# A change to a kernel

A Trainium2 kernel in raw Bass. Each change is traced through the code before it is run; then its result is given, and at the end why.

## The inputs

The reference program's inputs, by name, type and shape:

~~~text
x: float32 [128, 64, 128]
ctx_1024: float32 [128, 64, 128]
cond_1024: float32 [128, 128]
L0_xcond_Wq: float32 [128, 128]
L0_xcond_bq: float32 [128]
L0_xcond_Wkv: float32 [128, 256]
L0_xcond_bkv: float32 [256]
L0_xcond_Wp: float32 [128, 128]
L0_xcond_bp: float32 [128]
L0_xcond_Wss_q: float32 [128, 256]
L0_xcond_bss_q: float32 [256]
L0_xcond_Wss_kv: float32 [128, 256]
L0_xcond_bss_kv: float32 [256]
~~~

## The kernel

This version passes the check below. Parts that the changes do not touch are left out, as marked.

~~~python
import concourse.bass as bass
from concourse import mybir
from contextlib import ExitStack
def cross_attention_kernel(
    nc: bass.Bass,
    x: bass.AP,
    ctx_in: bass.AP,
    cond: bass.AP,
    Wq: bass.AP,
    bq: bass.AP,
    Wkv: bass.AP,
    bkv: bass.AP,
# ... lines 13 to 19 left out
):
# ... lines 21 to 25 left out
    B, L, H = x.shape
    NH = 16
    DH = H // NH
    EPS = 1e-5
    SCALE = float(DH) ** -0.5
    P = 128
    HP = NH // 2
    R = 2 * DH
    NP = 4
    GB = 2 * NP
    COLS = GB * L
    GROUPS = B // GB
    Q_TERMS = [0, 0, 0, 1, 1, 2]
    K_TERMS = [0, 1, 2, 0, 1, 0]
    TERMS = len(Q_TERMS)
    SROWS = TERMS * R
    AROWS = SROWS + 4
    NEWTON = 3
    LINKS = 4 + 3 * NEWTON
    MAGIC = 0x5F3759DF
    RING = 3
    LAG = 3
    VC = 32
    x_g = x.rearrange("(g n b) s h -> g (b s) n h", n=NP, b=2)
    c_g = ctx_in.rearrange("(g n b) s h -> g (b s) n h", n=NP, b=2)
    o_g = out.rearrange("(g n b) s h -> g (b s) n h", n=NP, b=2)
    ctx = ExitStack()
    with ctx:
# ... lines 54 to 60 left out
        wq_r = sb("wq_r", [P, H])
        wk_r = sb("wk_r", [P, H])
        wss = sb("wss", [P, 2, 2 * H])
        row_bss = sb("row_bss", [1, 2, 2 * H])
        row_bq = sb("row_bq", [1, H])
        row_bkv = sb("row_bkv", [1, 2 * H])
        row_bq_r = sb("row_bq_r", [1, H])
        row_bk_r = sb("row_bk_r", [1, H])
        bp_all = sb("bp_all", [P, H])
        ones_row = sb("ones_row", [1, P])
        ident = sb("ident", [P, P])
        ident_b = sb("ident_b", [P, P], bf16)
        head_ones = sb("head_ones", [2 * 64, GB, 2, L], bf16)
        cnd = sb("cnd", [P, H])
        sig = sb("sig", [P, H])
        sil = sb("sil", [P, H])
        silT = sb("silT", [P, B])
        ada = sb("ada", [P, 4, B])
        fb = sb("fb", [P, 3, B])
        X = sb("X", [P, RING, NP, H])
        C = sb("C", [P, RING, NP, H])
        XB = sb("XB", [P, RING, NP, H])
# ... lines 83 to 88 left out
        XN = sb("XN", [P, 2 * NP, H])
        xT = sb("xT", [P, COLS])
        cT = sb("cT", [P, COLS])
        qk = sb("qk", [P, 2, COLS])
        qk_res = sb("qk_res", [P, 2, COLS])
        parts = sb("parts", [P, 2, 3, COLS], bf16)
        kspread = sb("kspread", [P, 3, GB, 2, L], bf16)
        QS = [sb(f"QS{i}", [P, HP, COLS], bf16) for i in range(RING)]
        KS = [sb(f"KS{i}", [P, HP, GB, 2 * L], bf16) for i in range(RING)]
        VB = [sb(f"VB{i}", [P, GB, HP, VC]) for i in range(RING)]
        nmax = sb("nmax", [P, 2, HP, NP])
        nmax_b = sb("nmax_b", [P, 2, 2 * HP * NP], bf16)
        nmaxT = sb("nmaxT", [P, P], bf16)
        E = sb("E", [P, 2, COLS])
        U = sb("U", [P, 2, COLS])
        rden = sb("rden", [P, 2, NP * 4, 2])
        ON = sb("ON", [P, NP, 2, 4, 2, DH])
        OT = sb("OT", [P, COLS])
        Y = sb("Y", [P, NP, H])
        def bank(name):
# ... lines 109 to 116 stand in the diff
        ident_zero = sem("ident_zero")
        ident_ready = sem("ident_ready")
        ones_ready = sem("ones_ready")
        zeros_ready = sem("zeros_ready")
        kones_in = sem("kones_in")
# ... lines 122 to 124 left out
        silT_done = sem("silT_done")
        silT_ready = sem("silT_ready")
# ... lines 127 to 130 left out
        x_in, c_in, y_out, m_in = sem("x_in"), sem("c_in"), sem("y_out"), sem("m_in")
        q_in = [sem(f"q_in{i}") for i in range(3)]
        k_in = [sem(f"k_in{i}") for i in range(3)]
        bstat_ready, meanvar_ready = [sem("bstat_ready0"), sem("bstat_ready1")], sem("meanvar_ready")
        root = [sem(f"root{i}") for i in range(LINKS)]
        xn_ready, cn_ready, xb_ready = sem("xn_ready"), sem("cn_ready"), sem("xb_ready")
        s_done = [sem(f"s_done{j}") for j in range(HP)]
        max_done = [sem(f"max_done{j}") for j in range(HP)]
        nmax_hi, nmax_lo = sem("nmax_hi"), sem("nmax_lo")
        mT_done, mT_ready = sem("mT_done"), sem("mT_ready")
        xT_done, cT_done = sem("xT_done"), sem("cT_done")
        xT_ready, cT_ready = sem("xT_ready"), sem("cT_ready")
        q_done, k_done, v_done = sem("q_done"), sem("k_done"), sem("v_done")
        q_ready, k_ready, v_ready = sem("q_ready"), sem("k_ready"), sem("v_ready")
        hi_ready = [sem("q_hi"), sem("k_hi")]
        res_ready = [sem("q_res"), sem("k_res")]
        mid_ready = [sem("q_mid"), sem("k_mid")]
        lo_ready = [sem("q_lo"), sem("k_lo")]
        kspread_ready = [sem(f"kspread_ready{i}") for i in range(3)]
        st_done = [sem(f"st_done{j}") for j in range(HP)]
        exp_done = [sem(f"exp_done{j}") for j in range(HP)]
        pv_done = [sem(f"pv_done{j}") for j in range(HP)]
        u_ready = [sem("u_ready0"), sem("u_ready1")]
        ut_done = [sem("ut_done0"), sem("ut_done1")]
        rden_ready = [sem("rden_ready0"), sem("rden_ready1")]
        on_ready = [sem("on_ready0"), sem("on_ready1")]
# ... lines 157 to 171 stand in the diff
            return (t - 1, slot - LAG, 1) if slot >= LAG else (t - 2, slot - LAG + HP, 2)
        def valued(t, slot):
            return attended(t, slot - 1) if slot else (t - 2, HP - LAG - 1, 2)
        def by_batch(ap):
            return ap.rearrange("p (b s) -> p b s", b=GB)
        def per_batch(src, g):
            return src[:, bass.ds(g * GB, GB)].unsqueeze(2).to_broadcast([P, GB, L])
        def used_up(eng, i, part, t):
            if i == 0:
                eng.wait_ge(q_in[part], 16 * Q_TERMS.count(part) * (t + 1))
            else:
                eng.wait_ge(kspread_ready[part], t + 1)
        block = ctx.enter_context(nc.Block())
        @block.sync
        def _(sp):
            sp.dma_start(cnd[:, :], cond).then_inc(cond_in, 16)
            sp.dma_start(wss[:, 0, :], Wss_q).then_inc(w_in, 16)
            sp.dma_start(wss[:, 1, :], Wss_kv).then_inc(w_in, 16)
            sp.dma_start(row_bss[:, 0, :], bss_q.unsqueeze(0)).then_inc(w_in, 16)
            sp.dma_start(row_bss[:, 1, :], bss_kv.unsqueeze(0)).then_inc(w_in, 16)
            sp.dma_start(X[:, 0], x_g[0]).then_inc(x_in, 16)
            sp.dma_start(C[:, 0], c_g[0]).then_inc(c_in, 16)
            sp.dma_start(wq[:, :], Wq).then_inc(w_in, 16)
            sp.dma_start(wkv[:, :], Wkv).then_inc(w_in, 16)
            sp.dma_start(wp[:, :], Wp).then_inc(w_in, 16)
            sp.dma_start(row_bq[:, :], bq.unsqueeze(0)).then_inc(w_in, 16)
            sp.dma_start(row_bkv[:, :], bkv.unsqueeze(0)).then_inc(w_in, 16)
            sp.dma_start(bp_all[:, :], bp.partition_broadcast(P)).then_inc(w_in, 16)
            sp.wait_ge(ones_ready, 2)
            for i in range(RING):
# ... lines 202 to 216 stand in the diff
                    for part in range(3):
                        sp.wait_ge(kspread_ready[part], t + 2)
                        for term in range(TERMS):
# ... lines 220 to 225 stand in the diff
            sp.wait_ge(y_out, 16 * GROUPS)
            sp.wait_ge(kones_in, 16 * 4 * RING)
        @block.gpsimd
        def _(pool):
            nc.gpsimd.memset(ident[:, :], 0.0).then_inc(ident_zero, 1)
            nc.gpsimd.memset(ident_b[:, :], 0.0).then_inc(ident_zero, 1)
            pool.wait_ge(ident_zero, 2)
            for m in (ident, ident_b):
# ... lines 234 to 246 stand in the diff
                        nc.gpsimd.tensor_tensor(parts[:, i, 2, :], qk_res[:, i, :], parts[:, i, 1, :],
                                                ALU.subtract).then_inc(lo_ready[i], 1)
                    new = (ring + 1) % RING
                    if late:
                        pool.wait_ge(y_ready, t - 1)
                    nc.gpsimd.tensor_tensor(XB[:, new], X[:, new],
                                            bp_all[:, :].unsqueeze(1).to_broadcast([P, NP, H]),
                                            ALU.add).then_inc(xb_ready, 1)
            steps(pool, step)
        @block.scalar
        def _(act):
            act.wait_ge(cond_in, 16)
            nc.scalar.activation(sig[:, :], cnd[:, :], ACT.Exp, scale=-1.0).then_inc(cond_exp, 1)
            def normalise(g, ring, inputs, n0, ready):
                for n in range(NP):
                    ins = nc.scalar.activation(XN[:, n0 + n, :], inputs[:, ring, n, :], ACT.Identity,
                                               bias=shift[:, n0 + n:n0 + n + 1], scale=rstd[:, n0 + n:n0 + n + 1])
                ins.then_inc(ready, 1)
            def exp(g, j, prev):
                act.wait_ge(st_done[j], g + 1)
                if j >= 2:
                    act.wait_ge(pv_done[j - 2], g + 1)
                elif prev:
                    act.wait_ge(pv_done[j + 6], g)
                nc.scalar.activation(E[:, j % 2, :], T_ps[j % 2][:, :], ACT.Exp, scale=SCALE).then_inc(exp_done[j], 1)
            def unnormalised(g, half, prev):
# ... lines 273 to 289 stand in the diff
                        used_up(act, i, 0, t)
                    nc.scalar.activation(parts[:, i, 0, :], qk[:, i, :], ACT.Copy).then_inc(hi_ready[i], 1)
                def middle(i):
                    act.wait_ge(res_ready[i], t + 2)
                    if maxima:
                        used_up(act, i, 1, t)
                    nc.scalar.activation(parts[:, i, 1, :], qk_res[:, i, :], ACT.Copy).then_inc(mid_ready[i], 1)
                def exp_of_slot(slot):
# ... lines 298 to 342 stand in the diff
                            ins = nc.scalar.activation(
                                v_dst[64 * h2:64 * h2 + 64, :, b, :, h2 * DH:(h2 + 1) * DH],
# ... lines 345 to 361 stand in the diff
            nc.vector.memset(ones_row[:, :], 1.0).then_inc(ones_ready, 1)
            nc.vector.memset(head_ones[:, :, :, :].bitcast(fp32), 0.0).then_inc(cond_dve, 1)
            for v in VB:
                nc.vector.memset(v[:, :, :, :], 0.0).then_inc(cond_dve, 1)
            dve.wait_ge(cond_dve, 1 + RING)
            nc.vector.memset(head_ones[0:HP, :, 0, :], 1.0)
            nc.vector.memset(head_ones[64:64 + HP, :, 1, :], 1.0).then_inc(ones_ready, 1)
            for v in VB:
                nc.vector.memset(v[0:64, :, :, R:R + 1], 1.0)
                nc.vector.memset(v[64:128, :, :, R + 1:R + 2], 1.0).then_inc(cond_dve, 1)
            dve.wait_ge(cond_dve, 1 + 2 * RING)
            nc.vector.memset(kspread[:, :, :, :, :].bitcast(fp32), 0.0).then_inc(zeros_ready, 1)
            dve.wait_ge(w_in, 16 * N_W)
            for dst, src in ((wq_r, wq[:, :]), (wk_r, wkv[:, 0:H]), (row_bq_r, row_bq[:, :]),
                             (row_bk_r, row_bkv[:, 0:H])):
                ins = nc.vector.tensor_copy(dst[:, :].rearrange("i (r hp) -> i r hp", r=R),
                                            src.rearrange("i (hp r) -> i r hp", r=R))
# ... lines 379 to 381 left out
            dve.wait_ge(cond_dve, 2 + 2 * RING)
            nc.vector.reciprocal(sig[:, :], sig[:, :]).then_inc(cond_dve, 1)
# ... lines 384 to 396 stand in the diff
            def row_stats(g, ring, inputs, arrived, n0):
                dve.wait_ge(arrived, 16 * (g + 1))
                for n in range(NP):
                    ins = nc.vector.bn_stats(bstat[:, n0 + n, :], inputs[:, ring, n, :])
# ... lines 401 to 407 stand in the diff
                for n in range(2 * NP):
                    ins = nc.vector.bn_aggr(meanvar[:, n, :], bstat[:, n, :])
                ins.then_inc(meanvar_ready, 1)
            def root_link(g, i):
                i32 = mybir.dt.int32
                dve.wait_ge(meanvar_ready if i == 0 else root[i - 1], g + 1)
                if i == 0:
                    ins = nc.vector.tensor_scalar(var_eps[:, :], meanvar[:, :, 1], EPS, None, ALU.add)
                elif i == 1:
                    ins = nc.vector.tensor_scalar(newton[:, 0, :].bitcast(i32), var_eps[:, :].bitcast(i32), 1, None,
                                                  ALU.logical_shift_right)
                elif i == 2:
                    ins = nc.vector.tensor_scalar(rstd[:, :].bitcast(i32), newton[:, 0, :].bitcast(i32),
                                                  -1.0, float(MAGIC), ALU.mult, ALU.add)
                elif i == LINKS - 1:
                    ins = nc.vector.scalar_tensor_tensor(shift[:, :], meanvar[:, :, 0], -1.0, rstd[:, :],
                                                         ALU.mult, ALU.mult)
                elif i % 3 == 0:
                    ins = nc.vector.tensor_tensor(newton[:, 0, :], rstd[:, :], rstd[:, :], ALU.mult)
                elif i % 3 == 1:
                    ins = nc.vector.scalar_tensor_tensor(newton[:, 1, :], newton[:, 0, :], -0.5, var_eps[:, :],
                                                         ALU.mult, ALU.mult)
                else:
# ... lines 431 to 449 stand in the diff
                        dve.wait_ge(hi_ready[i], t + 1)
                        dve.wait_ge(res_ready[i], t + 1)
                    nc.vector.tensor_tensor(by_batch(qk[:, i, :]), by_batch(src[:, :]),
                                            per_batch(fb[:, i, :], t + 1), ALU.add).then_inc(ready, 1)
                def spread(part, ready):
                    dve.wait_ge(ready[1], t + 2)
                    if maxima:
                        dve.wait_ge(k_in[part], 16 * K_TERMS.count(part) * (t + 1))
                    for h2 in range(2):
                        p = slice(64 * h2, 64 * h2 + 64)
                        ins = nc.vector.tensor_copy(kspread[p, part, :, h2, :], by_batch(parts[p, 1, part, :]))
                    ins.then_inc(kspread_ready[part], 1)
                def maximum(j):
                    dve.wait_ge(s_done[j], t + 1)
                    if j == 0 and early:
                        dve.wait_ge(nmax_lo, t)
                    nc.vector.tensor_reduce(nmax[:, :, j, :].rearrange("p h n -> p n h"),
# ... lines 467 to 473 stand in the diff
                    if since(t, 3):
                        dve.wait_ge(ot_done, t - 2)
                    for h in range(2):
                        ins = nc.vector.tensor_tensor(
                            ON[:, :, half, :, h, :],
                            src[:, :, h * DH:(h + 1) * DH].rearrange("p (n j) d -> p n j d", n=NP),
# ... lines 480 to 549 stand in the diff
                        dve.wait_ge(mT_done, t)
                    flat = nmax[:, :, :, :].rearrange("p h j n -> p (h j n)")
                    nc.vector.tensor_copy(nmax_b[:, 0, :], flat).then_inc(nmax_hi, 1)
                    dve.wait_ge(nmax_hi, t + 1)
                    nc.vector.tensor_tensor(nmax_b[:, 1, :], flat, nmax_b[:, 0, :],
                                            ALU.subtract).then_inc(nmax_lo, 1)
                if late:
                    dve.wait_ge(yp_done, t - 1)
# ... lines 558 to 576 stand in the diff
            ins.then_inc(ada_done, 1)
            pe.wait_ge(ada_ready, 1)
# ... lines 579 to 585 stand in the diff
            pe.wait_ge(fb_ready, 1)
            def scores_k(g, ring, j, prev):
                if j >= 2:
                    pe.wait_ge(exp_done[j - 2], g + 1)
                elif prev:
                    pe.wait_ge(exp_done[j + 6], g)
                for b in range(GB):
                    ins = nc.tensor.matmul(T_ps[j % 2][:, b * L:(b + 1) * L], KS[ring][0:AROWS, j, b, :],
                                           QS[ring][0:AROWS, j, b * L:(b + 1) * L], start=True, stop=True)
# ... lines 595 to 608 stand in the diff
                    elif early:
                        pe.wait_ge(max_done[j + 6], t)
                    for b in range(2):
                        for n in range(NP):
                            c = (2 * n + b) * L
                            ins = nc.tensor.matmul(
                                S_ps[j % 2][64 * b:64 * b + 64, n * 2 * L:(n + 1) * 2 * L],
# ... lines 616 to 726 stand in the diff
_OUTS = [((128, 64, 128), 'float32')]
def kernel(**inputs):
# ... lines 729 to 745 left out
~~~

## The check

Each version is built for the chip and then run in the instruction-level simulator with its race detector on. The run must end, and the outputs must be finite and agree with the reference within bounds. A version can fail by a data race, a semaphore race, a deadlock, NaN or inf, wrong values, a read of memory that it has not written, or a refusal by the build. The simulator fills memory that was never written with NaN and refuses most reads of bytes that still belong to an earlier tile. The race detector takes semaphore waits and drains, with what follows from them, as order. Queue order serves between TensorE's matmuls and transposes, except in the row-tile case below; on another engine it does not order a compute instruction's write after an earlier compute instruction's read, whatever the distance. It also counts as data races, when nothing orders them, two engines on one PSUM bank and 32-partition quadrant, reads included; two matmuls from different row tiles of one tiling mode into one bank and quadrant; and two Pool instructions in which different Q7 cores both read or both write the same 16 partitions, the cores being counted from each operand's start partition. A wait on an engine's compute instruction covers its earlier compute instructions. Most reads of SBUF or PSUM bytes last written under another tensor's name are refused, padding included.

## Change 1, to the kernel above

~~~diff
--- before.py
+++ after.py
@@ -109,8 +109,10 @@
             return ctx.enter_context(nc.psum_tensor(name, [P, 512], fp32))
         S_ps = [bank("S0"), bank("S1")]
         T_ps = [bank("T0"), bank("T1")]
-        O_ps = [bank("O0"), bank("O1")]
-        M_ps = [bank("M0"), bank("M1")]
+        O_ps = bank("O")
+        A_ps = bank("bankA")
+        B_ps = bank("bankB")
+        C_ps = bank("bankC")
         w_in = sem("w_in")
         w_ready = sem("w_ready")
         cond_in = sem("cond_in")
@@ -157,15 +159,16 @@
         ot_done, ot_ready, yp_done, y_ready = sem("ot_done"), sem("ot_ready"), sem("yp_done"), sem("y_ready")
         N_W = 10
         def steps(eng, step):
-            first, last = 3, 3 + (GROUPS - 2 - 3) // RING * RING
-            for t in range(-1, first):
-                step(t, t % RING, stats=True, prep=True, maxima=t >= 0, early=t >= 1, late=t >= 2)
-            with eng.Fori(first, last, RING) as t:
+            first, last = 3, 3 + (GROUPS - 3 - 3) // RING * RING
+            for t in range(-2, first):
+                step(t, t % RING, load=True, norm=True, prep=t >= -1, maxima=t >= 0, early=t >= 1, late=t >= 2)
+            with eng.Fori(first, last - RING + 1, RING) as t:
                 for i in range(RING):
-                    step(t + i, (first + i) % RING, stats=True, prep=True, maxima=True, early=True, late=True)
+                    step(t + i, (first + i) % RING, load=True, norm=True, prep=True, maxima=True, early=True,
+                         late=True)
             for t in range(last, GROUPS + 2):
-                step(t, t % RING, stats=t + 2 < GROUPS, prep=t + 1 < GROUPS, maxima=t < GROUPS,
-                     early=t - 1 < GROUPS, late=True)
+                step(t, t % RING, load=t + 3 < GROUPS, norm=t + 2 < GROUPS, prep=t + 1 < GROUPS,
+                     maxima=t < GROUPS, early=t - 1 < GROUPS, late=True)
         def since(t, n):
             return not isinstance(t, int) or t >= n
         def attended(t, slot):
@@ -202,15 +205,18 @@
                 for r in range(4):
                     sp.dma_start(KS[i][SROWS + r:SROWS + r + 1, :, :, :],
                                  head_ones[64 * (r % 2):64 * (r % 2) + HP, :, :, :]).then_inc(kones_in, 16)
-            def step(t, ring, stats, prep, maxima, early, late):
+            def step(t, ring, load, norm, prep, maxima, early, late):
                 if since(t, 3):
                     sp.wait_ge(y_ready, t - 2)
                     sp.dma_start(o_g[t - 3], Y[:, :, :]).then_inc(y_out, 16)
-                if stats:
-                    if since(t, 1):
-                        sp.wait_ge(xb_ready, t)
-                    sp.dma_start(X[:, (ring + 2) % RING], x_g[t + 2]).then_inc(x_in, 16)
-                    sp.dma_start(C[:, (ring + 2) % RING], c_g[t + 2]).then_inc(c_in, 16)
+                if early:
+                    sp.wait_ge(mT_ready, t)
+                    sp.dma_start(QS[(ring - 1) % RING][SROWS:AROWS, :, :], nmaxT[:, :]).then_inc(m_in, 16)
+                if load:
+                    if since(t, 0):
+                        sp.wait_ge(xb_ready, t + 1)
+                    sp.dma_start(X[:, ring], x_g[t + 3]).then_inc(x_in, 16)
+                    sp.dma_start(C[:, ring], c_g[t + 3]).then_inc(c_in, 16)
                 if prep:
                     if late:
                         sp.wait_ge(st_done[HP - 1], t - 1)
@@ -220,6 +226,11 @@
                             if K_TERMS[term] == part:
                                 sp.dma_start(KS[(ring + 1) % RING][term * R:(term + 1) * R, :, :, :],
                                              kspread[:, part, :, :, :]).then_inc(k_in[part], 16)
+                        sp.wait_ge((hi_ready, mid_ready, lo_ready)[part][0], t + 2)
+                        for term in range(TERMS):
+                            if Q_TERMS[term] == part:
+                                sp.dma_start(QS[(ring + 1) % RING][term * R:(term + 1) * R, :, :],
+                                             parts[:, 0, part, :]).then_inc(q_in[part], 16)
             steps(sp, step)
             sp.wait_ge(y_ready, GROUPS)
             sp.dma_start(o_g[GROUPS - 1], Y[:, :, :]).then_inc(y_out, 16)
@@ -234,13 +245,13 @@
                 nc.gpsimd.affine_select(out=m[:, :], in_=m[:, :], compare_op=ALU.not_equal, fill=1.0, base=0,
                                         pattern=[[-1, P]], channel_multiplier=1).then_inc(ident_ready, 1)
             pool.wait_ge(w_in, 16 * N_W)
-            def step(t, ring, stats, prep, maxima, early, late):
-                if prep:
-                    for i in range(2):
+            def step(t, ring, load, norm, prep, maxima, early, late):
+                if prep:
+                    for i in (1, 0):
                         pool.wait_ge(hi_ready[i], t + 2)
                         nc.gpsimd.tensor_tensor(qk_res[:, i, :], qk[:, i, :], parts[:, i, 0, :],
                                                 ALU.subtract).then_inc(res_ready[i], 1)
-                    for i in range(2):
+                    for i in (1, 0):
                         pool.wait_ge(mid_ready[i], t + 2)
                         if maxima:
                             used_up(pool, i, 2, t)
@@ -273,17 +284,9 @@
                 act.wait_ge(pv_done[4 * half + 3], g + 1)
                 if prev:
                     act.wait_ge(ut_done[half], g)
-                nc.scalar.activation(U[:, half, :], O_ps[half][:, :], ACT.Copy).then_inc(u_ready[half], 1)
-            act.wait_ge(root[-1], 1)
-            normalise(0, 0, X, 0, xn_ready)
-            normalise(0, 0, C, NP, cn_ready)
-            def step(t, ring, stats, prep, maxima, early, late):
+                nc.scalar.activation(U[:, half, :], O_ps[:, :], ACT.Copy).then_inc(u_ready[half], 1)
+            def step(t, ring, load, norm, prep, maxima, early, late):
                 new = (ring + 1) % RING
-                def q_stack(part):
-                    for term in range(TERMS):
-                        if Q_TERMS[term] == part:
-                            act.dma_start(QS[new][term * R:(term + 1) * R, :, :],
-                                          parts[:, 0, part, :]).then_inc(q_in[part], 16)
                 def first(i):
                     act.wait_ge((q_ready, k_ready)[i], t + 2)
                     if maxima:
@@ -298,45 +301,40 @@
                     g, j, behind = attended(t, slot)
                     if early if behind == 1 else late:
                         exp(g, j, since(t, behind + 1))
+                exp_of_slot(0)
                 if early:
                     act.wait_ge(mT_done, t)
                     if late:
                         act.wait_ge(m_in, 16 * (t - 1))
-                    nc.scalar.activation(nmaxT[:, :], M_ps[1][:, 0:P // 2].bitcast(bf16),
+                    nc.scalar.activation(nmaxT[:, :], B_ps[:, 0:P // 2].bitcast(bf16),
                                          ACT.Copy).then_inc(mT_ready, 1)
-                    act.wait_ge(mT_ready, t)
-                    act.dma_start(QS[(ring - 1) % RING][SROWS:AROWS, :, :], nmaxT[:, :]).then_inc(m_in, 16)
-                exp_of_slot(0)
-                if late:
-                    unnormalised(t - 2, 0, since(t, 3))
                 exp_of_slot(1)
+                if prep:
+                    first(1)
                 exp_of_slot(2)
                 if prep:
                     first(0)
-                    if late:
-                        act.wait_ge(st_done[HP - 1], t - 1)
-                    act.wait_ge(hi_ready[0], t + 2)
-                    q_stack(0)
                 exp_of_slot(3)
-                if prep:
-                    first(1)
                 if late:
                     unnormalised(t - 2, 1, since(t, 3))
                 if prep:
+                    middle(1)
+                exp_of_slot(4)
+                if norm:
+                    act.wait_ge(root[-1], t + 3)
+                    if prep:
+                        act.wait_ge(cT_done, t + 2)
+                    normalise(t + 2, (ring + 2) % RING, C, NP, cn_ready)
+                if prep:
                     middle(0)
-                exp_of_slot(4)
-                if prep:
-                    act.wait_ge(mid_ready[0], t + 2)
-                    q_stack(1)
                 exp_of_slot(5)
                 if prep:
-                    middle(1)
                     act.wait_ge(v_done, t + 2)
                     if not maxima:
                         act.wait_ge(zeros_ready, 1)
                     if late:
                         act.wait_ge(pv_done[HP - 1], t - 1)
-                    v_src = M_ps[0][:, :].rearrange("p (n hp h2 d) -> p n hp h2 d", n=NP, hp=HP, h2=2)
+                    v_src = A_ps[:, :].rearrange("p (n hp h2 d) -> p n hp h2 d", n=NP, hp=HP, h2=2)
                     v_dst = VB[new][:, :, :, :].rearrange("p (n b) hp c -> p n b hp c", b=2)
                     for b in range(2):
                         for h2 in range(2):
@@ -345,17 +343,13 @@
                                 v_src[64 * b:64 * b + 64, :, :, h2, :], ACT.Copy)
                     ins.then_inc(v_ready, 1)
                 exp_of_slot(6)
-                if stats:
-                    act.wait_ge(root[-1], t + 3)
-                    act.wait_ge(xT_done, t + 2)
+                if norm:
+                    if prep:
+                        act.wait_ge(xT_done, t + 2)
                     normalise(t + 2, (ring + 2) % RING, X, 0, xn_ready)
                 exp_of_slot(7)
-                if prep:
-                    act.wait_ge(lo_ready[0], t + 2)
-                    q_stack(2)
-                if stats:
-                    act.wait_ge(cT_done, t + 2)
-                    normalise(t + 2, (ring + 2) % RING, C, NP, cn_ready)
+                if early:
+                    unnormalised(t - 1, 0, late)
             steps(act, step)
         @block.vector
         def _(dve):
@@ -384,13 +378,13 @@
             dve.wait_ge(cond_dve, 3 + 2 * RING)
             nc.vector.tensor_tensor(sil[:, :], cnd[:, :], sig[:, :], ALU.mult).then_inc(silu_ready, 1)
             dve.wait_ge(silT_done, 1)
-            nc.vector.tensor_copy(silT[:, :], M_ps[0][:, 0:B]).then_inc(silT_ready, 1)
+            nc.vector.tensor_copy(silT[:, :], A_ps[:, 0:B]).then_inc(silT_ready, 1)
             dve.wait_ge(ada_done, 1)
-            a4 = M_ps[1][:, :].rearrange("p (a b) -> p a b", a=4)
+            a4 = B_ps[:, :].rearrange("p (a b) -> p a b", a=4)
             nc.vector.tensor_scalar(ada[:, 0:4:2, :], a4[:, 0:4:2, :], 1.0, None, ALU.add)
             nc.vector.tensor_copy(ada[:, 1:4:2, :], a4[:, 1:4:2, :]).then_inc(ada_ready, 1)
             dve.wait_ge(fb_done, 1)
-            nc.vector.tensor_copy(fb[:, :, :], M_ps[0][:, 0:3 * B].rearrange("p (a b) -> p a b", a=3))\
+            nc.vector.tensor_copy(fb[:, :, :], A_ps[:, 0:3 * B].rearrange("p (a b) -> p a b", a=3))\
                 .then_inc(fb_ready, 1)
             dve.wait_ge(fb_ready, 1)
             dve.wait_ge(ada_ready, 1)
@@ -401,7 +395,7 @@
                 ins.then_inc(bstat_ready[n0 // NP], 1)
             def await_row_stats(g):
                 if since(g, 1):
-                    dve.wait_ge(cn_ready, g)
+                    dve.wait_ge(xn_ready, g)
                 dve.wait_ge(bstat_ready[0], g + 1)
                 dve.wait_ge(bstat_ready[1], g + 1)
             def mean_and_variance():
@@ -431,19 +425,13 @@
                     ins = nc.vector.scalar_tensor_tensor(rstd[:, :], newton[:, 1, :], 1.5, rstd[:, :],
                                                          ALU.add, ALU.mult)
                 ins.then_inc(root[i], 1)
-            row_stats(0, 0, X, x_in, 0)
-            row_stats(0, 0, C, c_in, NP)
-            await_row_stats(0)
-            mean_and_variance()
-            for i in range(LINKS):
-                root_link(0, i)
-            def step(t, ring, stats, prep, maxima, early, late):
+            def step(t, ring, load, norm, prep, maxima, early, late):
                 def scaled(src, dst, i, done, used, ready):
-                    dve.wait_ge(done, t + 2)
-                    if maxima:
-                        dve.wait_ge(used, t + 1)
+                    dve.wait_ge(done, t + 3)
+                    if prep:
+                        dve.wait_ge(used, t + 2)
                     nc.vector.tensor_tensor(by_batch(dst[:, :]), by_batch(src[:, :]),
-                                            per_batch(ada[:, i, :], t + 1), ALU.mult).then_inc(ready, 1)
+                                            per_batch(ada[:, i, :], t + 2), ALU.mult).then_inc(ready, 1)
                 def biased(src, i, done, ready):
                     dve.wait_ge(done, t + 2)
                     if maxima:
@@ -467,7 +455,7 @@
                                             S_ps[j % 2][:, :].rearrange("p (n h k) -> p n h k", n=NP, h=2),
                                             AX.X, ALU.max, negate=True).then_inc(max_done[j], 1)
                 def divide(half):
-                    src = M_ps[half][:, :].rearrange("p (n c) -> p n c", c=VC)
+                    src = (A_ps, B_ps)[half][:, :].rearrange("p (n c) -> p n c", c=VC)
                     dve.wait_ge(ut_done[half], t - 1)
                     nc.vector.reciprocal(rden[:, half], src[:, :, R:R + 2]).then_inc(rden_ready[half], 1)
                     dve.wait_ge(rden_ready[half], t - 1)
@@ -480,70 +468,58 @@
                             rden[:, half, :, h].rearrange("p (n j) -> p n j", n=NP).unsqueeze(3)
                                 .to_broadcast([P, NP, 4, DH]), ALU.mult)
                     ins.then_inc(on_ready[half], 1)
-                if prep:
-                    scaled(M_ps[0], xT, 0, xT_done, q_done, xT_ready)
-                if maxima:
-                    maximum(0)
-                if prep:
-                    scaled(M_ps[1], cT, 2, cT_done, v_done, cT_ready)
-                if maxima:
-                    maximum(1)
-                if stats:
+                def maximum_of_slot(slot):
+                    if maxima:
+                        maximum(slot)
+                def root_links(start, stop):
+                    if norm:
+                        for i in range(start, stop):
+                            root_link(t + 2, i)
+                if prep:
+                    biased(C_ps, 1, k_done, k_ready)
+                if norm:
+                    row_stats(t + 2, (ring + 2) % RING, C, c_in, NP)
+                maximum_of_slot(0)
+                if prep:
+                    biased(A_ps, 0, q_done, q_ready)
+                if norm:
                     row_stats(t + 2, (ring + 2) % RING, X, x_in, 0)
                 if prep:
-                    biased(M_ps[0], 0, q_done, q_ready)
-                if maxima:
-                    maximum(2)
-                if stats:
-                    row_stats(t + 2, (ring + 2) % RING, C, c_in, NP)
-                if prep:
-                    biased(M_ps[1], 1, k_done, k_ready)
-                if stats:
+                    spread(0, hi_ready)
+                if norm:
                     await_row_stats(t + 2)
-                if maxima:
-                    maximum(3)
-                if stats:
+                maximum_of_slot(1)
+                if norm:
                     mean_and_variance()
-                    root_link(t + 2, 0)
+                root_links(0, 1)
+                maximum_of_slot(2)
+                root_links(1, 4)
                 if late:
                     divide(0)
-                if stats:
-                    root_link(t + 2, 1)
-                if prep:
-                    spread(0, hi_ready)
-                if stats:
-                    root_link(t + 2, 2)
-                if maxima:
-                    maximum(4)
-                if stats:
-                    root_link(t + 2, 3)
+                root_links(4, 7)
+                maximum_of_slot(3)
+                root_links(7, 10)
                 if late:
                     divide(1)
-                if stats:
-                    for i in range(4, 7):
-                        root_link(t + 2, i)
-                if maxima:
-                    maximum(5)
-                if stats:
-                    for i in range(7, 10):
-                        root_link(t + 2, i)
+                root_links(10, LINKS)
                 if prep:
                     spread(1, mid_ready)
-                if stats:
-                    for i in range(10, LINKS):
-                        root_link(t + 2, i)
-                if maxima:
-                    maximum(6)
+                maximum_of_slot(4)
+                if norm:
+                    scaled(C_ps, cT, 2, cT_done, v_done, cT_ready)
+                maximum_of_slot(5)
                 if late:
                     dve.wait_ge(ot_done, t - 1)
                     if since(t, 3):
                         dve.wait_ge(yp_done, t - 2)
-                    nc.vector.tensor_tensor(by_batch(OT[:, :]), by_batch(M_ps[1][:, :]),
+                    nc.vector.tensor_tensor(by_batch(OT[:, :]), by_batch(B_ps[:, :]),
                                             per_batch(fb[:, 2, :], t - 2), ALU.add).then_inc(ot_ready, 1)
-                if maxima:
-                    maximum(7)
                 if prep:
                     spread(2, lo_ready)
+                maximum_of_slot(6)
+                if norm:
+                    scaled(C_ps, xT, 0, xT_done, q_done, xT_ready)
+                maximum_of_slot(7)
                 if maxima:
                     dve.wait_ge(max_done[HP - 1], t + 1)
                     if early:
@@ -558,19 +534,19 @@
                     dve.wait_ge(xb_ready, t - 1)
                     if since(t, 3):
                         dve.wait_ge(y_out, 16 * (t - 2))
-                    nc.vector.tensor_tensor(Y[:, :, :], M_ps[0][:, :].rearrange("p (n h) -> p n h", n=NP),
+                    nc.vector.tensor_tensor(Y[:, :, :], A_ps[:, :].rearrange("p (n h) -> p n h", n=NP),
                                             XB[:, (ring - 2) % RING], ALU.add).then_inc(y_ready, 1)
             steps(dve, step)
         @block.tensor
         def _(pe):
             pe.wait_ge(ident_ready, 2)
             pe.wait_ge(silu_ready, 1)
-            nc.tensor.transpose(M_ps[0][:, 0:B], sil[:, :], ident[:, :]).then_inc(silT_done, 1)
+            nc.tensor.transpose(A_ps[:, 0:B], sil[:, :], ident[:, :]).then_inc(silT_done, 1)
             pe.wait_ge(ones_ready, 1)
             pe.wait_ge(w_in, 16 * N_W)
             pe.wait_ge(silT_ready, 1)
             for a in range(4):
-                dst = M_ps[1][:, a * B:(a + 1) * B]
+                dst = B_ps[:, a * B:(a + 1) * B]
                 cols = slice(a % 2 * H, (a % 2 + 1) * H)
                 nc.tensor.matmul(dst, wss[:, a // 2, cols], silT[:, :], start=True, stop=False)
                 ins = nc.tensor.matmul(dst, row_bss[:, a // 2, cols], ones_row[:, :], start=False, stop=True)
@@ -579,7 +555,7 @@
             pe.wait_ge(w_ready, 1)
             for a, (w, row, src) in enumerate(((wq_r[:, :], row_bq_r[:, :], 1), (wk_r[:, :], row_bk_r[:, :], 3),
                                                (wkv[:, H:2 * H], row_bkv[:, H:2 * H], 3))):
-                dst = M_ps[0][:, a * B:(a + 1) * B]
+                dst = A_ps[:, a * B:(a + 1) * B]
                 nc.tensor.matmul(dst, w, ada[:, src, :], start=True, stop=False)
                 ins = nc.tensor.matmul(dst, row, ones_row[:, :], start=False, stop=True)
             ins.then_inc(fb_done, 1)
@@ -595,14 +571,16 @@
                 ins.then_inc(st_done[j], 1)
             def values(g, ring, j, prev):
                 pe.wait_ge(exp_done[j], g + 1)
-                if prev and j % 4 == 0:
-                    pe.wait_ge(u_ready[j // 4], g)
+                if j == 4:
+                    pe.wait_ge(u_ready[0], g + 1)
+                elif prev and j == 0:
+                    pe.wait_ge(u_ready[1], g)
                 r = 32 * (j % 4)
                 for b in range(GB):
-                    ins = nc.tensor.matmul(O_ps[j // 4][r:r + VC, b * L:(b + 1) * L], VB[ring][:, b, j, :],
+                    ins = nc.tensor.matmul(O_ps[r:r + VC, b * L:(b + 1) * L], VB[ring][:, b, j, :],
                                            E[:, j % 2, b * L:(b + 1) * L], start=True, stop=True)
                 ins.then_inc(pv_done[j], 1)
-            def step(t, ring, stats, prep, maxima, early, late):
+            def step(t, ring, load, norm, prep, maxima, early, late):
                 def scores_q(j):
                     if j >= 2:
                         pe.wait_ge(max_done[j - 2], t + 1)
@@ -616,111 +594,117 @@
                                 QS[ring][0:SROWS, j, c:c + L], KS[ring][0:SROWS, j, 2 * n + b, :],
                                 start=True, stop=True)
                     ins.then_inc(s_done[j], 1)
-                def heads_of_slot(slot):
+                def attention_of_slot(slot):
+                    g, j, behind = attended(t, slot)
+                    if early if behind == 1 else late:
+                        scores_k(g, (ring - behind) % RING, j, since(t, behind + 1))
                     g, j, behind = valued(t, slot)
                     if early if behind == 1 else late:
                         values(g, (ring - behind) % RING, j, since(t, behind + 1))
+                def maxima_of_slot(slot):
                     if maxima:
                         scores_q(slot)
-                    g, j, behind = attended(t, slot)
-                    if early if behind == 1 else late:
-                        scores_k(g, (ring - behind) % RING, j, since(t, behind + 1))
-                def transposed(ps, n0, done):
+                def transposed(n0, done):
                     for n in range(NP):
-                        ins = nc.tensor.transpose(ps[:, n * P:(n + 1) * P], XN[:, n0 + n, :], ident[:, :])
+                        ins = nc.tensor.transpose(C_ps[:, n * P:(n + 1) * P], XN[:, n0 + n, :], ident[:, :])
                     ins.then_inc(done, 1)
                 def outputs_back(half):
                     pe.wait_ge(u_ready[half], t - 1)
                     for n in range(NP):
-                        ins = nc.tensor.transpose(M_ps[half][:, n * P:(n + 1) * P],
+                        ins = nc.tensor.transpose((A_ps, B_ps)[half][:, n * P:(n + 1) * P],
                                                   U[:, half, n * P:(n + 1) * P], ident[:, :])
                     ins.then_inc(ut_done[half], 1)
-                if prep:
-                    pe.wait_ge(xn_ready, t + 2)
+                attention_of_slot(0)
+                if early:
+                    pe.wait_ge(nmax_lo, t)
+                    if since(t, 3):
+                        pe.wait_ge(ot_ready, t - 2)
+                    elif late:
+                        pe.wait_ge(mT_ready, t - 1)
+                    nc.tensor.transpose(B_ps[:, 0:P // 2].bitcast(bf16),
+                                        nmax_b[:, :, :].rearrange("p a c -> p (a c)"),
+                                        ident_b[:, :]).then_inc(mT_done, 1)
+                if prep:
+                    pe.wait_ge(cT_ready, t + 2)
+                    pe.wait_ge(xT_ready, t + 2)
+                    nc.tensor.matmul(C_ps[:, :], wk_r[:, :], cT[:, :], start=True, stop=True).then_inc(k_done, 1)
+                if maxima:
+                    for part in range(3):
+                        pe.wait_ge(k_in[part], 16 * K_TERMS.count(part) * (t + 1))
+                        pe.wait_ge(q_in[part], 16 * Q_TERMS.count(part) * (t + 1))
+                maxima_of_slot(0)
+                attention_of_slot(1)
+                if prep:
+                    pe.wait_ge(xT_ready, t + 2)
                     if since(t, 3):
                         pe.wait_ge(y_ready, t - 2)
                     elif maxima:
                         pe.wait_ge(v_ready, t + 1)
-                    transposed(M_ps[0], 0, xT_done)
-                if maxima:
-                    for part in range(3):
-                        pe.wait_ge(q_in[part], 16 * Q_TERMS.count(part) * (t + 1))
-                        pe.wait_ge(k_in[part], 16 * K_TERMS.count(part) * (t + 1))
-                heads_of_slot(0)
+                    nc.tensor.matmul(A_ps[:, :], wq_r[:, :], xT[:, :], start=True, stop=True).then_inc(q_done, 1)
+                maxima_of_slot(1)
+                attention_of_slot(2)
+                maxima_of_slot(2)
                 if early:
-                    pe.wait_ge(nmax_lo, t)
-                    if since(t, 3):
-                        pe.wait_ge(ot_ready, t - 2)
-                    else:
-                        pe.wait_ge(k_ready, t + 1)
-                    nc.tensor.transpose(M_ps[1][:, 0:P // 2].bitcast(bf16),
-                                        nmax_b[:, :, :].rearrange("p a c -> p (a c)"),
-                                        ident_b[:, :]).then_inc(mT_done, 1)
-                if prep:
-                    pe.wait_ge(cn_ready, t + 2)
-                    if early:
-                        pe.wait_ge(mT_ready, t)
-                    elif maxima:
-                        pe.wait_ge(k_ready, t + 1)
-                    transposed(M_ps[1], NP, cT_done)
-                heads_of_slot(1)
-                if prep:
-                    pe.wait_ge(xT_ready, t + 2)
-                    nc.tensor.matmul(M_ps[0][:, :], wq_r[:, :], xT[:, :], start=True, stop=True).then_inc(q_done, 1)
-                heads_of_slot(2)
-                if prep:
-                    pe.wait_ge(cT_ready, t + 2)
-                    nc.tensor.matmul(M_ps[1][:, :], wk_r[:, :], cT[:, :], start=True, stop=True).then_inc(k_done, 1)
+                    pe.wait_ge(m_in, 16 * t)
+                    if not late:
+                        pe.wait_ge(kones_in, 16 * 4 * RING)
+                attention_of_slot(3)
                 if late:
                     if prep:
                         pe.wait_ge(q_ready, t + 2)
                     else:
                         pe.wait_ge(y_ready, t - 2)
                     outputs_back(0)
+                maxima_of_slot(3)
                 if early:
-                    pe.wait_ge(m_in, 16 * t)
-                    if not late:
-                        pe.wait_ge(kones_in, 16 * 4 * RING)
-                heads_of_slot(3)
-                if late:
-                    if prep:
-                        pe.wait_ge(k_ready, t + 2)
-                    elif early:
+                    pe.wait_ge(v_ready, t)
+                attention_of_slot(4)
+                if late:
+                    if early:
                         pe.wait_ge(mT_ready, t)
                     else:
                         pe.wait_ge(ot_ready, t - 2)
                     outputs_back(1)
-                if early:
-                    pe.wait_ge(v_ready, t)
-                heads_of_slot(4)
+                maxima_of_slot(4)
+                attention_of_slot(5)
                 if prep:
                     if late:
                         pe.wait_ge(on_ready[0], t - 1)
                     else:
                         pe.wait_ge(q_ready, t + 2)
-                    pe.wait_ge(cT_ready, t + 2)
                     for n in range(NP):
-                        ins = nc.tensor.matmul(M_ps[0][:, n * H:(n + 1) * H], cT[:, n * P:(n + 1) * P],
+                        ins = nc.tensor.matmul(A_ps[:, n * H:(n + 1) * H], cT[:, n * P:(n + 1) * P],
                                                wkv[:, H:2 * H], start=True, stop=True)
                     ins.then_inc(v_done, 1)
-                heads_of_slot(5)
+                if norm:
+                    pe.wait_ge(cn_ready, t + 3)
+                    if prep:
+                        pe.wait_ge(k_ready, t + 2)
+                    transposed(NP, cT_done)
+                maxima_of_slot(5)
+                attention_of_slot(6)
                 if late:
                     pe.wait_ge(on_ready[0], t - 1)
                     pe.wait_ge(on_ready[1], t - 1)
                     for n in range(NP):
-                        ins = nc.tensor.transpose(M_ps[1][:, n * P:(n + 1) * P],
+                        ins = nc.tensor.transpose(B_ps[:, n * P:(n + 1) * P],
                                                   ON[:, n].rearrange("p a j h d -> p (a j h d)"), ident[:, :])
                     ins.then_inc(ot_done, 1)
-                heads_of_slot(6)
+                maxima_of_slot(6)
+                attention_of_slot(7)
+                if norm:
+                    pe.wait_ge(xn_ready, t + 3)
+                    pe.wait_ge(cT_ready, t + 3)
+                    transposed(0, xT_done)
                 if late:
                     pe.wait_ge(ot_ready, t - 1)
                     if prep:
                         pe.wait_ge(v_ready, t + 2)
                     for n in range(NP):
-                        ins = nc.tensor.matmul(M_ps[0][:, n * H:(n + 1) * H], OT[:, n * P:(n + 1) * P],
+                        ins = nc.tensor.matmul(A_ps[:, n * H:(n + 1) * H], OT[:, n * P:(n + 1) * P],
                                                wp[:, :], start=True, stop=True)
                     ins.then_inc(yp_done, 1)
-                heads_of_slot(7)
+                maxima_of_slot(7)
             steps(pe, step)
 _INS = ['x', 'ctx_1024', 'cond_1024', 'L0_xcond_Wq', 'L0_xcond_bq', 'L0_xcond_Wkv', 'L0_xcond_bkv', 'L0_xcond_Wp',
         'L0_xcond_bp', 'L0_xcond_Wss_q', 'L0_xcond_bss_q', 'L0_xcond_Wss_kv', 'L0_xcond_bss_kv']
~~~

### Trace

1. The diff, in order.
   - Banks: O0, O1, M0, M1 become O, bankA, bankB, bankC, so S0, S1, T0, T1 plus four is still eight.
   - `steps`: starts at t = -2; flags become load/norm/prep/maxima/early/late; the loop end changes.
   - SP: loads three groups ahead into `X[:, ring]` and `C[:, ring]`; takes over the `m_in` and `q_in` DMAs.
   - Pool: i runs (1, 0).
   - ACT: stacks gone, C normalised before X, `unnormalised(t - 1, 0, late)` last.
   - DVE: biased k/q, stats, links, divides, scaled cT/xT in new slots.
   - PE: scores_k before values before scores_q; k and the transposes on C; q, outputs 0, v, y on A; maxima, outputs 1, OT on B.

2. Trip counts. B = 128, L = 64, GB = 8, so GROUPS = 16. `last` = 3 + 10//3*3 = 12. The loop gets (3, 10, 3): t = 3, 6, 9, covering 3..11; the tail covers 12..17. Loads `x_g[t + 3]` for t = -2..12 give groups 1..15, and group 0 is preloaded. The largest index in the loop is 9+2+3 = 14. The ring of t = -2 is 1, and (t+3)%3 equals ring. Closed.

3. Can `X[:, ring]` or C be overwritten while group t is in use? The SP wait `xb_ready, t + 1` means XB of group t, made by Pool in step t-1 (count t+1). Pool had waited `mid_ready[0]` for that step, which ACT issues after both normalisations of step t-2; those follow the row statistics. C is covered by the same chain. At t = 0 the wait is 1, from step -1. At the start groups 0, 1 and 2 may be in flight on `x_in`. Before the change groups 0 and 1 already shared that queue and semaphore with no wait on `x_in` between them. The Trainium skill's DMA page warns that early engine completions of a later DMA can fill an earlier count. The check accepted that form for two DMAs of this one queue; a third adds no new kind of waiter. A small doubt stays.

4. Bank C. k matmul in step t waits `cT_ready, t + 2` and `xT_ready, t + 2`; these counts start at t = -2, so step t-1 leaves t+2. `transposed(NP, ...)` waits `k_ready, t + 2`; `transposed(0, ...)` waits `cT_ready, t + 3`. Every DVE read ends before the next PE write. At t = -2 there is no earlier use. cT is rewritten after `v_done, t + 2`, which follows k on PE; xT after `q_done, t + 2`. At t = 14 no norm runs, and step 13 left 16 = t+2.

5. Bank A. q waits `y_ready, t - 2` (Y first at t = 2, so step t-1 leaves t-2), or for t = 0..2 `v_ready, t + 1`. outputs_back(0) waits `q_ready`; v waits `on_ready[0], t - 1`; y waits `v_ready, t + 2`. In the tail outputs_back(0) waits `y_ready, t - 2`, and y waits `ot_ready`, behind both divides. ACT reads A only for v, between v_done and v_ready. Closed.

6. Bank B. The maxima transpose waits `ot_ready, t - 2`; at t = 2 `mT_ready, 1`; at t = 1 only the old ada read, behind `ada_ready`. outputs_back(1) waits `mT_ready, t`, or at t = 17 `ot_ready, 15`, left by step 16. OT waits both on_ready. No pair of engines meets in the bank.

7. Bank O now holds both halves. Can values j = 4 overwrite half 0 before ACT copies it? `pe.wait_ge(u_ready[0], g + 1)` stands at j = 4, and j = 5..7 follow on PE. j = 0 waits `u_ready[1], g`. The copy of half 0 waits `pv_done[3]`, issued in slot 7, and runs at the end of ACT step t; values(t-1, 4) is slot 0 of step t+1. Its wait `ut_done[0]` ≥ t-1 is met by step t's outputs_back(0). Half 1: pv_done[7] is slot 3, its ACT copy precedes exp slot 4, and values(t-1, 0) is slot 4. No cycle.

8. Moved DMAs. `m_in` waits `mT_ready, t`; ACT rewrites nmaxT after `m_in, 16*(t-1)`. QS rows 96..99 of group t-1 replace group t-4, whose last scores_k was covered by the `st_done[7]` wait of SP step t-1, or at t = 16 by that of step 14. The QS stack follows the `st_done[HP - 1], t - 1` wait, the last reader of group t-2, and the hi/mid/lo[0] waits cover the source. Rewrites of parts wait on `q_in` through used_up.

9. Pool order. Formerly the last subtraction was i = 1, and `spread(2, lo_ready)` waited for it. Now the last is i = 0, awaited only by SP. Can the next step's Pool write of `qk_res[:, 0]` race that read, since Pool queue order does not count? The write waits `hi_ready[0], t + 2`, hence q_ready and q_done. The q matmul follows PE's wait on `q_in[2]` before `maxima_of_slot(0)`; that DMA was issued after `lo_ready[0]`. It holds from t = 0; t = -1 has no earlier read. For i = 1, DVE's `spread(2, ...)` waits lo_ready[1], then k_ready and hi_ready[1] follow. Closed.

10. Statistics. C is normalised first now, and await_row_stats waits `xn_ready, g`, which covers the C normalisation before it on ACT and the last link behind root[-1]. rstd, shift and meanvar are safe; bstat is covered by DVE's earlier wait on meanvar_ready. XN halves wait cT_done and xT_done at t+2, left by step t-1. links 0..12 are all issued: (0,1), (1,4), (4,7), (7,10), (10,13).

11. Deadlock, middle step. PE slot 0 needs nmax_lo from DVE step t-1, and q_in/k_in from SP step t-1.
   - ACT first(1) follows exp slot 1, which needs attention(1), after scores_q(0), whose S bank waits are from step t-1.
   - DVE spread(0) needs first(1); maximum(1) follows. PE reaches scores_q(2) needing of DVE's work in this step only max_done[0].
   - divide(0) needs outputs_back(0), issued before scores_q(3); divide(1) needs outputs_back(1), before scores_q(4), and u_ready[1] after exp slot 3.
   - The links then end, ACT normalises C after exp slot 4, PE transposes before scores_q(5), and DVE scales cT before maximum(5).
   - OT is issued before scores_q(6) and added before maximum(6). xT is transposed before scores_q(7), scaled before maximum(7).
   - spread(1) needs middle(1), which ACT issues before waiting for the links; spread(2) needs lo_ready[1], whose Pool inputs hi[0] and mid[1] are earlier.
   - m_in needs mT_ready only after `y_ready, t - 2`, from step t-1.

   No circle.

12. Ends. At t = -2 only load and norm run: row statistics wait x_in 16, transposes wait cn_ready 1, scaled waits cT_done 1. At t = -1, k waits 1 and 1. At t = 17 only late work runs: slots 0..2 give scores 5..7 and slots 0..3 values 4..7 of group 15; SP stores o_g[14], then o_g[15] after y_ready 16. Y waits y_out 16*(t-2), met by SP's store in the same step.

13. Forecast. No fault was found. The riskiest new access is the reuse of the one O bank, closed by `pe.wait_ge(u_ready[0], g + 1)`; next is Pool's reordered qk_res, closed by PE's `q_in` wait before q. Residual doubt lies in the shared x_in count at the start and in left-out lines. The version is expected to pass.

Verdict before the run: it passes the check (chance of passing: 86 in 100).

### Result

The version failed with a semaphore race.

~~~text
SemaphoreRace: DVE (I-1270) waits for semaphore $118 c_in >= 32, which can be met by SP (I-79) (incremented it to 32) and also by SP (I-81) (incremented it to 48): on hardware the wait may pass after either.
~~~

## Trying a fix

DVE's wait for `c_in >= 32` is `row_stats(1, ...)` in step -1. SP's I-79 is group 1's C load from step -2, and I-81 is group 2's from step -1. No wait separates those loads, because `xb_ready` is awaited only from t = 0. Moving the load to `t + 3` set this off. Before, the load of group t+2 followed a wait on work behind DVE's count for group t+1; now that count, `16 * (t + 3)`, is awaited in DVE step t, while SP's `xb_ready, t + 1` reaches only Pool step t-1. So later steps share the slip, and so does `x_in` in step -1. Each load must follow the increments that this wait counts. SP itself awaiting both semaphores at `16 * (t + 3)` supplies that at every step; waiting for DVE's statistics would shorten the lookahead.

~~~diff
--- before.py
+++ after.py
@@ -216,4 +216,6 @@
                     if since(t, 0):
                         sp.wait_ge(xb_ready, t + 1)
+                    sp.wait_ge(x_in, 16 * (t + 3))
+                    sp.wait_ge(c_in, 16 * (t + 3))
                     sp.dma_start(X[:, ring], x_g[t + 3]).then_inc(x_in, 16)
                     sp.dma_start(C[:, ring], c_g[t + 3]).then_inc(c_in, 16)
~~~

Before group t+3 is requested, exactly groups 0 to t+2 have been issued, so both counts can reach `16 * (t + 3)`: 16 at t = -2 and 32 at t = -1. Each next increment then follows everything DVE's current wait counts. SP waits only for loads it issued earlier, so no circle arises. The remaining risk is a second fault in the reordered banks or stacks that this early message hid; the trace's other chains hold on recounting. Chance of passing: 82 in 100.

The patched version passed the check.

The run confirms that the added waits satisfy the check; on a chip the patched version was not run. They cure the fault: each load now starts after the previous group has landed, so successive groups' loads no longer overlap, and SP's later work waits too. The cause's "Each load must follow the increments" is too strict: following DVE's wait also serves. Its "Before" sentence fails for group 1, loaded at t = -1 without such a wait.

## Why change 1 failed

An increment that a `>=` wait does not count is safe when it is ordered after that wait or after the increments that the wait counted. Before the change, the `kspread_ready` waits of SP's step t-1 protected the load of group t+2 from t = 0 on: DVE posts those counts in its step t-1, after both `row_stats` calls for group t+1. `xb_ready` >= t reached only Pool's step t-2. After the change the same `kspread_ready` waits still reach only DVE's step t-1, while the wait at stake stands in DVE's step t. A chip could be harmed: the Trainium skill's DMA page reports stale reads when two DMAs in flight share one semaphore.

The trace in hindsight. Step 3 went wrong. It raised the right mechanism, cited the warning, then closed it with "a third adds no new kind of waiter", leaning on the passing kernel's groups 0 and 1. It never compared each load with the DVE wait for the preceding count.

The doubt was also confined to `x_in` "At the start". Substituting t = 3 would have shown the rest, though the failing run never got there: the C load takes `c_in` from 96 to 112 after `xb_ready` >= 4, which Pool posts in step 2, and other waits that need nothing from DVE's step 3, while `row_stats(5, ...)` on C in step 3 waits for 96. The patched version has SP wait for 96 on both `x_in` and `c_in` first.

Step 3's chain does protect the ring slot from being overwritten, but protecting the buffer does not protect the count. Step 12 checked that the first waits are reachable, not which DMAs could meet them. Step 13 carried the understated doubt into a pass.

To carry over. When a change moves DMA loads that share a semaphore relative to their consumer's waits, check for each load that its issue is ordered after the consumer's wait for the previous count, or after the increments which that wait counts, at the start and in a steady step, apart from whether the destination buffer is free.
